# A change to a kernel

A Trainium2 kernel in raw Bass. Each change is traced through the code before it is run; then its result is given, and at the end why.

## The inputs

From the reference program:

~~~python
kernel_name = 'mk_sandwich_d1_jaxref_r2_48c96b'
~~~

The reference program's inputs, by name, type and shape:

~~~text
L0_attn_r: float32 [8, 2048, 512]
L0_attn_B_re: float32 [64]
L0_attn_B_im: float32 [64]
L0_attn_C_re: float32 [512, 64]
L0_attn_C_im: float32 [512, 64]
L0_attn_P_re: float32 [64]
L0_attn_P_im: float32 [64]
L0_attn_Q_re: float32 [64]
L0_attn_Q_im: float32 [64]
L0_attn_diag_re: float32 [64]
L0_attn_diag_im: float32 [64]
L0_attn_step: float32 [1]
L0_attn_D: float32 [1]
L0_ffn_wf: float32 [512, 512]
L0_ffn_uf: float32 [512, 512]
L0_ffn_bf: float32 [512]
L0_ffn_wi: float32 [512, 512]
L0_ffn_ui: float32 [512, 512]
L0_ffn_bi: float32 [512]
L0_ffn_wc: float32 [512, 512]
L0_ffn_uc: float32 [512, 512]
L0_ffn_bc: float32 [512]
L0_ffn_wo: float32 [512, 512]
L0_ffn_uo: float32 [512, 512]
L0_ffn_bo: float32 [512]
L0_ffn_in_c: float32 [512]
~~~

## The kernel

This version passes the check below. Parts that the changes do not touch are left out, as marked.

~~~python
import math
import numpy as np
import concourse.bass as bass
from concourse import mybir
from contextlib import ExitStack
F32 = mybir.dt.float32
F16 = mybir.dt.float16
I32 = mybir.dt.int32
ALU = mybir.AluOpType
ACT = mybir.ActivationFunctionType
AX = mybir.AxisListType
L, B, H, N = 2048, 8, 512, 64
NK = 16
G = 32
NG = H // G
EPS = 1e-5
WORDS = 53188
SM_PB = 0
SM_STEP = SM_PB + 8 * 65
# ... lines 20 to 25 left out
SM_ID = SM_SIN + 16
# ... lines 27 to 29 left out
SM_END = SM_MH + 1
# ... lines 31 to 34 left out
class Queue:
    def __init__(self):
        self.items = []
    def add(self, fn, wait=(), inc=None, by=1):
        self.items.append((fn, list(wait), inc, by))
        if inc is None:
            return None
        inc.n += by
        return (inc, inc.n)
    def hold(self, wait):
        self.items.append((None, list(wait), None, 0))
    def play(self, eng):
        seen = {}
        for fn, wait, inc, by in self.items:
            for t in wait:
# ... lines 50 to 52 left out
                if seen.get(s, 0) < v:
# ... lines 54 to 58 left out
            if inc is not None:
                ins.then_inc(inc.handle, by)
def s4_lstm_program(nc, x, xr, xg, wts, cst, small, four, out):
    ctx = ExitStack()
    with ctx:
        big = ctx.enter_context(nc.sbuf_tensor("big", [128, WORDS], F32))
        bank = [ctx.enter_context(nc.psum_tensor(f"bank{i}", [128, 512], F32)) for i in range(8)]
        kpad = nc.dram_tensor("kpad", (H, 256), F32, kind="Internal")
        yd = nc.dram_tensor("yd", (NG, 128, NK, B, G), F32, kind="Internal").ap()
        wd = nc.dram_tensor("wd", (8, 128, 2, 4, 512), F16, kind="Internal").ap()
        pe, act, dve, pool, sp = (Queue() for _ in range(5))
        sems = []
        def sem(name):
            s = Sem(ctx.enter_context(nc.semaphore(name)))
            sems.append(s)
            return s
        top = [0]
        def take(n):
            a = top[0]
            top[0] += n
            assert top[0] <= WORDS, top[0]
            return big[:, a:a + n]
        def copy(e, o, i):
            return e.tensor_copy(o, i)
# ... lines 83 to 86 left out
        sm = take(SM_END)
        invS = take(4)
        ident = sm[:, SM_ID:SM_ID + 128]
        one = sm[:, SM_ONE:SM_ONE + 128]
        mhalf = sm[:, SM_MH:SM_MH + 1]
        s_sm = sem("s_sm")
        t_sm = sp.add(lambda e: e.dma_start(sm, small), inc=s_sm, by=16)
        keep = top[0]
        C16 = take(512).bitcast(F16).rearrange("p (l h) -> p l h", l=2)
        Ak = take(8 * 128).bitcast(F16).rearrange("p (k l n) -> p k l n", k=8, l=2)
        Gm = take(128).bitcast(F16).rearrange("p (l n) -> p l n", l=2)
# ... lines 98 to 100 left out
        def rows16():
            return take(4096).bitcast(F16).rearrange("p (k l h b) -> p k l h b", k=16, l=2, h=G)
        def states():
            return take(15 * 256).bitcast(F16).rearrange("p (k l h b) -> p k l h b", k=15, l=2, h=G)
        def cols():
            return take(4096).bitcast(F16).rearrange("p (l h t) -> p l h t", l=2, h=G)
# ... lines 107 to 117 left out
        stg = [take(1024).rearrange("p (k h b) -> p k h b", k=4, h=G) for _ in range(3)]
# ... lines 119 to 123 left out
        Y = [take(4096).rearrange("p (k b h) -> p k b h", k=16, b=8) for _ in range(2)]
        win_at = top[0]
        win = take(2048)
        wout = take(2048).bitcast(F16).rearrange("p (l n) -> p l n", l=2)
# ... lines 128 to 130 left out
        s_cst, s_four, s_kp = sem("s_cst"), sem("s_four"), sem("s_kp")
        s_dv, s_pl, s_ac, s_pe = sem("s_dv"), sem("s_pl"), sem("s_ac"), sem("s_pe")
        s_x = [sem(f"s_x{i}") for i in range(3)]
        Fo = take(16 * 2 * 128).rearrange("p (k f s) -> p k f s", k=16, f=2)
        xt = [take(4096).rearrange("p (b h) -> p b h", b=8) for _ in range(3)]
        st6 = take(8 * 6 * 2).rearrange("p (i b s) -> p i b s", i=2, b=8)
        q1, q2, q3 = (take(1024).rearrange("p (k n) -> p k n", k=16) for _ in range(3))
# ... lines 138 to 142 left out
        Kh = Kw.bitcast(F16).rearrange("p (m s l) -> p m s l", m=4, l=2)
# ... lines 144 to 149 left out
        EE = [take(256).rearrange("p (a n) -> p a n", a=2) for _ in range(2)]
# ... lines 151 to 160 left out
        def load_x(k):
            w = t_stat[k - 3] if k >= 3 else []
            t_x[k] = sp.add(lambda e: e.dma_start(xt[k % 3], xv[k]), wait=w, inc=s_x[k % 3], by=16)
        load_x(0)
        t_cst = sp.add(lambda e: e.dma_start(Cst, cst), inc=s_cst, by=16)
        load_x(1)
        t_four = sp.add(lambda e: e.dma_start(Fo, four), inc=s_four, by=16)
# ... lines 168 to 171 left out
        def tt(o, a, b, op):
            return lambda e: e.tensor_tensor(o, a, b, op)
        def ts(o, a, s1, op0, s2=None, op1=None):
            if op1 is None:
                return lambda e: e.tensor_scalar(o, a, s1, None, op0)
            return lambda e: e.tensor_scalar(o, a, s1, s2, op0, op1)
        PB = sm[:, SM_PB:SM_PB + 520].rearrange("p (r n) -> p r n", r=8)
# ... lines 179 to 182 left out
        cosl = sm[:, SM_COS:SM_COS + 16]
        sinl = sm[:, SM_SIN:SM_SIN + 16]
        dmod = sm[:, SM_DM:SM_DM + 64]
        MUL, ADD, SUB = ALU.mult, ALU.add, ALU.subtract
# ... lines 187 to 195 left out
        C(ts(tau, sm[:, SM_STEP:SM_STEP + 1], 1e-6, ALU.max), t_sm)
# ... lines 197 to 205 left out
        def denom():
# ... lines 207 to 211 left out
            t2_ = D(tt(di, bc(s2, 64), q2, SUB))
            t = A(lambda e: e.activation(q3, di, ACT.Square), t2_)
            freq["sq"] = t
        def rec():
            D(tt(q1, q1, q3, ADD), freq["sq"])
# ... lines 217 to 223 left out
        C(ts(a_, a_, -1.0, MUL, 1.0, ADD))
        C(tt(t1, a_, a_, MUL))
        C(tt(t2, b_, b_, MUL))
        C(tt(den, t1, t2, ADD))
# ... lines 228 to 232 left out
        def cmul(E_, orr, oi, ar, ai, br_, bi_, w1, w2):
            E_(tt(w1, ar, br_, MUL))
            E_(tt(w2, ai, bi_, MUL))
            E_(tt(orr, w1, w2, SUB))
            E_(tt(w1, ar, bi_, MUL))
            E_(tt(w2, ai, br_, MUL))
            return E_(tt(oi, w1, w2, ADD))
# ... lines 240 to 243 left out
        C(lambda e: e.tensor_reduce(sg[0], row(t1), AX.X, ADD), e=1)
        C(lambda e: e.tensor_reduce(sg[1], row(t2), AX.X, ADD), e=1)
        C(ts(sg[0], sg[0], ht, MUL, 1.0, ADD))
# ... lines 247 to 249 left out
        C(tt(sg[2], sg[2], sg[3], ADD))
# ... lines 251 to 257 left out
        C(tt(Tr, t1, t2, SUB))
        C(ts(t1, HQr, sg[5], MUL))
        C(ts(t2, HQi, sg[4], MUL))
        C(tt(Ti, t1, t2, ADD))
# ... lines 262 to 267 left out
        C(tt(w1, w2, w1, SUB))
        C(ts(w2, dmod, sg[6], MUL))
        C(tt(er, w1, w2, ADD))
        C(ts(w1, row(Ti), col(HPr), MUL))
        C(ts(w2, row(Tr), col(HPi), MUL))
        C(tt(w1, w1, w2, ADD))
        C(ts(w2, dmod, sg[7], MUL))
        C(tt(ei, w2, w1, SUB))
        E0 = EE[0][:, 0, :]
        C(lambda e: copy(e, E0[0:64, 0:64], er[0:64, :]))
        C(lambda e: e.tensor_scalar(E0[0:64, 64:128], ei[0:64, :], -1.0, None, MUL))
        C(lambda e: copy(e, E0[64:128, 0:64], ei[64:128, :]))
        t_E = C(lambda e: copy(e, E0[64:128, 64:128], er[64:128, :]))
        t_neg = C(lambda e: e.tensor_scalar(Cst[64:128, :], Cst[64:128, :], -1.0, None, MUL), t_cst)
        t_ak, t_sq = {}, {}
        def power(k, E):
            D(tt(As[:, k, :], E, ident, ADD))
            t = D(ts(As[:, k, :], As[:, k, :], 64.0, MUL))
            P(lambda e: copy(e, Ak[:, k, 0, :], As[:, k, :]), t)
            t_ak[k] = P(tt(Ak[:, k, 1, :], As[:, k, :], Ak[:, k, 0, :], SUB))
        def turn_first():
            t_sq["t"] = pe.add(lambda e: e.transpose(bank[4][:, 0:128], E0, ident), wait=[t_E, t_sm], inc=s_pe)
        def square_pe(k):
            if k == 0:
                t_sq[0] = D(lambda e: copy(e, EE[0][:, 1, :], bank[4][:, 0:128]), t_sq["t"], t_E)
            cur, bk = EE[k % 2], bank[4 + k % 2]
            pe.add(lambda e: e.matmul(bk[:, 0:128], cur[:, 1, :], cur[:, 0, :], start=True, stop=True), wait=[t_sq[k]])
            t_sq[k, "p"] = pe.add(lambda e: e.matmul(bk[:, 128:256], cur[:, 0, :], cur[:, 1, :], start=True, stop=True), inc=s_pe)
            power(k, cur[:, 0, :])
        def square(k):
            cur, nxt, bk = EE[k % 2], EE[(k + 1) % 2], bank[4 + k % 2]
            ps = bk[:, 0:256].rearrange("p (a n) -> p a n", a=2)
            t_sq[k + 1] = D(lambda e: e.scalar_tensor_tensor(nxt, cur, 2.0, ps, MUL, ADD), t_sq[k, "p"])
# ... lines 301 to 304 left out
        def factors():
            cmul(C, QBr, QBi, Qr, Qi, Br, Bi, rr[20], rr[21])
            cmul(C, QPr, QPi, Qr, Qi, Pr, Pi, rr[20], rr[21])
            for o_, (wr, wi) in enumerate(((QBr, QBi), (QPr, QPi))):
                C(lambda e, o_=o_, wr=wr: copy(e, CF[0:64, 2 * o_:2 * o_ + 1], col(wr)[0:64]))
                C(lambda e, o_=o_, wi=wi: copy(e, CF[0:64, 2 * o_ + 1:2 * o_ + 2], col(wi)[0:64]))
                C(lambda e, o_=o_, wi=wi: copy(e, CF[64:128, 2 * o_:2 * o_ + 1], col(wi)[64:128]))
                C(lambda e, o_=o_, wr=wr: e.tensor_scalar(CF[64:128, 2 * o_ + 1:2 * o_ + 2], col(wr)[64:128], -1.0, None, MUL))
            freq["CF"] = chain[0]
            for o_, (wr, wi) in enumerate(((Br, Bi), (Pr, Pi))):
# ... lines 315 to 321 left out
                for f, (p_, q_) in enumerate(((a, b), (c, a))):
# ... lines 323 to 325 left out
        def turn_E():
            freq["ET"] = []
            for q in range(4):
                bk = bank[6 + q % 2]
                for c in range(4):
                    t = pe.add(lambda e, q=q, c=c, bk=bk: e.transpose(bk[:, c * 128:(c + 1) * 128], EL[:, 4 * q + c, :], ident),
                               wait=[freq["E"], *freq["ET"][q - 2:q - 1 if q >= 2 else 0]], inc=s_pe)
                freq["ET"].append(A(lambda e, q=q, bk=bk: e.activation(
                    ET[:, 4 * q:4 * q + 4, :], bk[:, :].rearrange("p (k n) -> p k n", k=4), ACT.Copy), t))
        def inverse(o_, src, ticks):
            bk = bank[6 + o_]
            for k in range(16):
                t = pe.add(lambda e, k=k: e.matmul(bk[:, 0:256], src[:, k, :], Fo[:, k].rearrange("p f s -> p (f s)"), start=(k == 0), stop=(k == 15)),
                           wait=[*ticks, *freq["ET"], t_four], inc=s_pe if k == 15 else None)
            freq["o", o_] = t
        def inverse_out(o_):
            bk, t = bank[6 + o_], freq["o", o_]
            freq["O", o_] = A(lambda e: e.activation(OE[:, o_].rearrange("p f s -> p (f s)"), bk[:, 0:256], ACT.Copy), t)
# ... lines 344 to 348 left out
        def kappa2():
            t = freq["sums"]
            k10r, k10i, k11r, k11i, n1, n2, n3, n4, n5, kr, ki = (kap[:, r, :] for r in range(2, 13))
            src = bank[7][:, 0:64].rearrange("p (k c) -> p c k", c=4)
            for r, k_ in enumerate((k10r, k10i, k11r, k11i)):
                freq["ksum"] = D(tt(k_, src[:, r, :], cosl, MUL), t)
            D(ts(k11r, k11r, 1.0, ADD))
            D(tt(n1, k11r, k11r, MUL))
            D(tt(n2, k11i, k11i, MUL))
            D(tt(n1, n1, n2, ADD))
# ... lines 359 to 361 left out
            D(tt(n2, n2, n3, ADD))
# ... lines 363 to 365 left out
            D(tt(n2, n2, n3, SUB))
            D(tt(ki, n2, n1, MUL))
        def kappa_E():
# ... lines 369 to 371 left out
            D(tt(KL[:, :, 0:64], q1, q2, ADD))
            D(tt(q1, bc(kr, 64), di, MUL))
            D(tt(q2, bc(ki, 64), dr, MUL))
            freq["K"] = D(tt(KL[:, :, 64:128], q1, q2, SUB))
        def vectors():
            four_ = [(o_, f) for o_ in range(2) for f in range(2)]
            for a, (o_, f) in enumerate(four_):
                t = pe.add(lambda e, a=a, o_=o_, f=f: e.matmul(bank[0][:, 0:128], LT[:, 2 * o_ + f, :], OE[:, o_, f, :], start=(a == 0), stop=(a == 3)),
                           wait=[freq["f"], freq["O", 0], freq["O", 1]], inc=s_pe if a == 3 else None)
            tv = A(lambda e: e.activation(V, bank[0][:, 0:128], ACT.Copy), t)
            for a, (o_, f) in enumerate(four_):
                t = pe.add(lambda e, a=a, o_=o_, f=f: e.matmul(bank[1][:, 0:128], OE[:, o_, f, :], LT[:, 2 * o_ + f, :], start=(a == 0), stop=(a == 3)),
                           inc=s_pe if a == 3 else None)
            freq["Gs"] = A(lambda e: e.activation(Gs, bank[1][:, 0:128], ACT.Copy), t)
# ... lines 386 to 391 left out
        def kernel_out():
            b6 = bank[6][:, :].rearrange("p (m s) -> p m s", m=4)
            D(lambda e: copy(e, Ks, b6), freq["k"])
            D(ts(Ks[:, :, 0:1], Ks[:, :, 0:1], sm[:, SM_D:SM_D + 1], ADD))
# ... lines 396 to 398 left out
            freq["m"] = pe.add(lambda e: e.transpose(bank[7][0:3, 0:128], dg[:, 0:3], ident), wait=[t, freq["O", 1]], inc=s_pe)
        def kernel_max():
# ... lines 401 to 404 left out
            t = D(ts(dg[0:3, 4:7], ident[0:3, 0:3], m3, MUL))
            freq["m"] = pe.add(lambda e: e.matmul(bank[7][:, 128:131], one[0:3, :], dg[0:3, 4:7], start=True, stop=True), wait=[t], inc=s_pe)
        def kernel_parts():
            v, rv, rk, y, m = (scale[:, c:c + 1] for c in (0, 3, 5, 6, 7))
            D(lambda e: copy(e, scale[:, 0:3], bank[7][:, 128:131]), freq["m"])
            D(lambda e: e.reciprocal(scale[:, 3:6], scale[:, 0:3]))
            D(ts(m, scale[:, 4:5], rv, MUL, 16.0, MUL))
            D(ts(rk, rk, 4096.0, MUL))
            D(tt(y, rk, m, ALU.min))
            freq["gs"] = D(lambda e: e.reciprocal(scale[:, 8:9], y))
            D(ts(m, y, v, MUL, 32.0, MUL))
            D(ts(Cst, Cst, m, MUL), freq["k"])
            D(lambda e: copy(e, C16[:, 0, :], Cst))
            freq["C"] = D(tt(C16[:, 1, :], Cst, C16[:, 0, :], SUB))
            D(ts(Gs, Gs, rv, MUL, 2.0, MUL), freq["Gs"])
            D(lambda e: copy(e, Gm[:, 0, :], Gs))
            freq["G"] = D(tt(Gm[:, 1, :], Gs, Gm[:, 0, :], SUB))
            D(ts(Ks, Ks, y, MUL))
            D(lambda e: copy(e, Kh[:, :, 127:255, 0], Ks), (s_pl, s_pl.n))
            t = D(tt(Kh[:, :, 127:255, 1], Ks, Kh[:, :, 127:255, 0], SUB))
            freq["kp"] = sp.add(lambda e: e.dma_start(kpad.ap().rearrange("(m p) s -> p m s", p=128), Kw.rearrange("p (m s) -> p m s", m=4)),
                                wait=[t], inc=s_kp, by=16)
# ... lines 427 to 433 stand in the diff
            def total(b):
                return A(lambda e: e.activation(waste, xt[k % 3][:, b, :], ACT.Copy, accum_out=sums[:, i, 0, b - NB:b - NB + 1]), t_x[k])
            def mean():
                A(lambda e: e.activation(sums[:, i, 1, 0:8 - NB], sums[:, i, 0, 0:8 - NB], ACT.Copy, scale=-1.0 / H))
                A(lambda e: e.activation(mvk[:, k, NB:8, 0], sums[:, i, 0, 0:8 - NB], ACT.Copy, scale=1.0 / H))
            def square_sum(b):
                return A(lambda e: e.activation(waste, xt[k % 3][:, b, :], ACT.Square, bias=sums[:, i, 1, b - NB:b - NB + 1],
# ... lines 441 to 455 stand in the diff
                for b in rest:
                    total(b)
                mean()
                for b in rest:
                    ta = square_sum(b)
            t_stat[k] = [t, ta]
            ta = A(lambda e: e.activation(mvk[:, k, NB:8, 1], sums[:, i, 2, 0:8 - NB], ACT.Copy, scale=1.0 / H))
            for b in range(NB):
                t_aggr[k] = dve.add(lambda e, b=b: e.bn_aggr(mvk[:, k, b, :], st6[:, i, b, :]), wait=[t], inc=s_dv)
            P(ts(mvk[:, k, :, 1], mvk[:, k, :, 1], EPS, ADD), t_aggr[k], ta)
            t_mv[k] = P(tt(mvk[:, k, :, 1], mvk[:, k, :, 1], mhalf.to_broadcast([128, 8]), ALU.pow), t_sm)
        s_w, s_wd, s_wm, s_wp, s_wa, s_wl = (sem(n) for n in ("s_w", "s_wd", "s_wm", "s_wp", "s_wa", "s_wl"))
        t_w, t_wst, p1 = {}, {}, {}
        wbank = bank[7]
        def weight_tasks(n):
            g, i = n // 4, n % 4
            m = 2 * g + i % 2
            def load():
                t_w[n] = sp.add(lambda e: e.dma_start(win, wts[m]), wait=[t_w[n - 1, "used"]] if n else p1["end"], inc=s_w, by=16)
            VW = lambda fn, *w: dve.add(fn, wait=[(s_wm, s_wm.n), *w], inc=s_wm)
            def most(f):
                t_w[n, "used"] = VW(lambda e: e.tensor_reduce(mx[:, 2 + 4 * i + f:3 + 4 * i + f], win[:, 512 * f:512 * f + 512], AX.X, ALU.max,
# ... lines 478 to 480 left out
            def turn():
                t_w["p"] = pe.add(lambda e: e.transpose(wbank[0:1, 0:128], mx[:, 0:1], ident), wait=[t_w["m"], t_sm], inc=s_wp)
# ... lines 483 to 487 left out
            def most4():
                VW(lambda e: copy(e, scl[:, 0, g:g + 1], wbank[:, 0:1]), t_w["p"])
# ... lines 490 to 492 left out
            def cut(f):
                part = slice(512 * f, 512 * f + 512)
                t_w["h", f] = act.add(lambda e: e.activation(wout[:, 0, part], win[:, part], ACT.Copy, scale=scl[:, 1, g:g + 1]),
                                      wait=[t_w[n], t_w[g, "s"], t_wst.get("last")], inc=s_wa)
            def cut2(f):
                part = slice(512 * f, 512 * f + 512)
                t = dve.add(lambda e: e.scalar_tensor_tensor(wout[:, 1, part], win[:, part], scl[:, 1, g:g + 1], wout[:, 0, part], MUL, SUB),
                            wait=[t_w["h", f], t_wst.get("last")], inc=s_wl)
                t_w[n, "used"] = t
                if f == 3:
                    t_wst[m] = t_wst["last"] = sp.add(lambda e: e.dma_start(wd[m].rearrange("p l k o -> p l (k o)"), wout), wait=[t, t_w["h", f]], inc=s_wd, by=16)
# ... lines 504 to 507 left out
        def weights_at(i):
            at = []
            if i == 1:
                at += zip((-1, 2, 2, 3, 3), weight_tasks(0))
                at += zip((4, 8, 8, 9, 9, 11, 12, 13, 14, 15), weight_tasks(1))
            elif i < 16:
                at += zip((-1, 4, 6, 8, 10, 11, 12, 13, 14, 15) if i % 4 < 2 else (-1, 5, 7, 9, 11, 6, 8, 10, 12), weight_tasks(i))
            return {j: [f for a, f in at if a == j] for j in range(-1, 16)}
        s_u = [sem(f"s_u{i}") for i in range(3)]
        s_T = [sem(f"s_T{i}") for i in range(3)]
        s_y = [sem(f"s_y{i}") for i in range(2)]
        s_un, s_st, s_xe, s_mm, s_me, s_cv, s_gl, s_uh, s_ul, s_xh = (
            sem(n) for n in ("s_un", "s_st", "s_xe", "s_mm", "s_me", "s_cv", "s_gl", "s_uh", "s_ul", "s_xh"))
        t_u, t_un, t_uh, t_nm, t_T, t_cv, t_gl, t_xe, t_me, t_y = {}, {}, {}, {}, {}, {}, {}, {}, {}, {}
        bS, bM, bC = bank[0:2], bank[2:4], bank[4:7]
        NC = len(bC)
        def load_u(g, q):
            n = 4 * g + q
            if g < NG:
                t_u[n] = sp.add(lambda e: e.dma_start(stg[n % 3], xg[g][:, 1024 * q:1024 * q + 1024].rearrange("s (k h b) -> s k h b", k=4, h=G)),
                                wait=[t_un.get(n - 3)], inc=s_u[n % 3], by=16)
        def load_T(g, f):
            n = 2 * g + f
            w = [t_cv[(n - 3) // 2][16 * ((n - 3) % 2) + 15]] if n >= 3 else p1["end"] if n else []
            src = bass.AP(kpad, (g * G + 16 * f) * 256, [[1, 128], [256, 16], [1, 128]])
            t_T[n] = sp.add(lambda e: e.dma_start(T[n % 3], src), wait=[*w, freq["kp"]], inc=s_T[n % 3], by=16)
        def norm(g, q):
            n = 4 * g + q
            ug = stg[n % 3]
            st = lambda r: mvk[:, 4 * q:4 * q + 4, :, r].unsqueeze(2).to_broadcast([128, 4, G, 8])
            eng, s_n = (dve, s_ul) if n == 3 else (pool, s_un)
            t = eng.add(lambda e: e.tensor_tensor(ug, ug, st(0), SUB), wait=[t_u[n], t_mv[4 * q + 3]], inc=s_n)
            t_nm[n] = eng.add(lambda e: e.tensor_tensor(ug, ug, st(1), MUL), wait=[t], inc=s_n)
        def part_u(n, l, f):
            g, q = divmod(n, 4)
            hi, lo = (u[g % 3][:, 4 * q + 2 * f:4 * q + 2 * f + 2, c] for c in range(2))
            src = stg[n % 3][:, 2 * f:2 * f + 2]
            if l == 0:
                t_uh[n, f] = act.add(lambda e: e.activation(hi, src, ACT.Copy), wait=[t_nm[n], *([t_cv[g - 3][-1]] if g >= 3 else [])], inc=s_uh)
            else:
                t_un[n] = dve.add(tt(lo, src, hi, SUB), wait=[t_uh[n, f]], inc=s_ul)
# ... lines 549 to 552 left out
        def cut_out(o, hi, lo, ticks):
            t = act.add(lambda e: e.activation(hi, o, ACT.Copy, scale=BACK), wait=ticks, inc=s_xh)
            return dve.add(lambda e: e.scalar_tensor_tensor(lo, o, BACK, hi, MUL, SUB), wait=[t], inc=s_xe)
        def state_in(g, k):
            n = 15 * g + k
            o = bS[n % 2][:, 0:256]
            for a, (lw, lx) in enumerate(parts):
                t_st[n] = pe.add(lambda e, a=a, lw=lw, lx=lx: e.matmul(o, Gm[:, lw, :], u[g % 3][:, k, lx].rearrange("p h b -> p (h b)"), start=(a == 0), stop=(k == 0 and a == 2)),
                                 wait=[t_un[4 * g + k // 4], t_sb.get(n - 2), freq["G"]], inc=s_st if a == 2 else None)
        def state(g, k):
# ... lines 563 to 566 left out
            if k:
                for a, (lw, lx) in enumerate(parts):
# ... lines 569 to 572 left out
        def outm(g, i):
# ... lines 574 to 578 left out
            lo = 0 if k < 0 else w
            o = bM[n % 2][:, 0:(h1 - h0) * w].rearrange("p (h t) -> p h t", t=w)
            for a, (lw, lx) in enumerate(parts):
                r = C16[:, lx, g * G:(g + 1) * G].unsqueeze(2) if k < 0 else Mg[:, lx, h0:h1, 0:w]
                need = [t_mb.get(n - 2), freq["C"], t_ak[max(k, 0)]] + ([t_me[g, k - 1]] if k >= 0 else [])
                t = pe.add(lambda e, a=a, lw=lw, r=r: e.matmul(o, Ak[:, max(k, 0), lw, :], r, start=(a == 0), stop=(a == 2)), wait=need, inc=s_mm if a == 2 else None)
            t_mb[n] = t_me[g, k] = cut_out(o, Mg[:, 0, h0:h1, lo:lo + w], Mg[:, 1, h0:h1, lo:lo + w], [t] + ([t_cv[g - 2][-1]] if g >= 2 else []))
        def conv(g, h):
            q, bk = h % 4, bC[n_bank[0] % NC]
            w = [t_T[2 * g + h // 16], *(t_un[4 * g + p] for p in range(4)), t_xe[g, 14], t_me[g, 6]] + ([t_cb.get(n_bank[0] - NC)] if q == 0 else [])
            o = bk[:, q * 128:(q + 1) * 128].rearrange("p (k b) -> p k b", b=8)
            Th = T[(2 * g + h // 16) % 3].rearrange("p h t -> p (h t)").bitcast(F16).rearrange("p (h t l) -> p h t l", h=16, l=2)
            for a, (lw, lx) in enumerate(parts):
                pe.add(lambda e, a=a, lw=lw, lx=lx: e.matmul(o, Th[:, h % 16, :, lw], u[g % 3][:, :, lx, h, :], start=(a == 0), stop=False), wait=w)
            for a, (lw, lx) in enumerate(parts):
                t = pe.add(lambda e, a=a, lw=lw, lx=lx: e.matmul(o[:, 1:16], M[g % 2][:, lw, h, :], X[g % 2][:, :, lx, h, :], start=False, stop=(a == 2)),
                           inc=s_cv if a == 2 else None)
            t_cv.setdefault(g, []).append(t)
            if q == 3:
                w = [t] + ([t_y[g - 2]] if g >= 2 else [])
                oy = Y[g % 2].rearrange("p k b h -> p (k b) h")[:, :, h - 3:h + 1]
                t_cb[n_bank[0]] = t_gl[g] = act.add(
                    lambda e: e.activation(oy, bk[:, :].rearrange("p (h c) -> p c h", h=4), ACT.Gelu, scale=scale[:, 8:9]), wait=[*w, freq["gs"]], inc=s_gl)
                n_bank[0] += 1
        def store_y(g):
            t_y[g] = sp.add(lambda e: e.dma_start(yd[g], Y[g % 2]), wait=[t_gl[g]], inc=s_y[g % 2], by=16)
        t_W = {}
        w_at = [u1_at, stg_at, u1_at + 2048, win_at, conv0 + 4096, conv0 + 6144, conv0, conv0 + 2048]
        W = [big[:, a:a + 2048].bitcast(F16).rearrange("p (l k o) -> p l k o", l=2, k=4) for a in w_at]
        s_W = [sem(f"s_W{n}") for n in range(8)]
        def load_W(n, tick):
            t_W[n] = sp.add(lambda e: e.dma_start(W[n], wd[n]), wait=[tick, t_wst[n]], inc=s_W[n], by=16)
        load_x(2)
        for q in range(3):
            load_u(0, q)
        factors()
        turn_E()
        todo = {2: lambda: inverse(0, EL, []), 3: lambda: (turn_first(), square_pe(0)), 4: lambda: (square(0), kappa(), inverse_out(0)),
# ... lines 617 to 622 stand in the diff
                load_x(k + 3)
            if k in todo:
                todo[k]()
            if k % 4 == 3:
                norm(0, k // 4)
            if k in (6, 9, 13, 15):
                q = (6, 9, 13, 15).index(k)
# ... lines 630 to 652 stand in the diff
        p1["end"] = [(q, q.n) for q in (s_dv, s_pl, s_ac, s_pe, s_kp, s_four, *s_x)]
        for q in (pe, act, dve, pool):
            q.hold(p1["end"])
        counts = [3] * 5 + [1] * 7 + [3, 3, 2, 2]
        turn_of = [range(sum(counts[:j]), sum(counts[:j + 1])) for j in range(16)]
        state_in(1, 0)
        for i in range(1, NG + 1):
            tasks = weights_at(i)
            for f in tasks[-1]:
                f()
            if i == 1:
                load_T(0, 1)
            if i < NG:
                load_T(i, 0)
            if i == NG - 1:
                load_W(0, t_cv[NG - 3][-1])
                load_W(2, t_cv[NG - 3][-1])
                load_W(1, t_un[4 * NG - 1])
            if i == NG:
                load_W(3, t_w[15, "used"])
            for j in range(16):
                if i < NG and j < 15:
# ... lines 675 to 681 left out
                elif i + 1 < NG and j == 15:
                    state_in(i + 1, 0)
                for what in cuts_at.get((i, j), ()):
                    cut_u(*what)
                if j == 5 and 2 <= i < NG:
                    store_y(i - 2)
                if j == 9 and i < NG:
                    load_T(i, 1)
                for f in tasks[j]:
                    f()
        R, R1 = 11, 12
        now = [(s, s.n) for s in sems if s.n and s not in s_W]
        now_pe = [(s, v) for s, v in now if s not in (s_sm, s_cst, s_four, s_kp, s_w, s_wd, *s_x, *s_u, *s_T, *s_y)]
        free = [(m0_at, t0_at), (x0_at, x0_at + 3840), (keep, m0_at), (t0_at, x0_at), (stg_at + 2048, conv0), (x1_at, y0_at), (y0_at, win_at),
                (win_at + 2048, WORDS)]
        def take(n):
            for f, (a, b) in enumerate(free):
                if b - a >= n:
                    free[f] = (a + n, b)
                    return big[:, a:a + n]
            raise AssertionError(free)
        yt = [take(1024).rearrange("p (g b h) -> p g b h", g=NG, b=2) for _ in range(2)]
# ... lines 704 to 710 stand in the diff
        cf = take(1024).rearrange("p (m t) -> p m t", m=4)
# ... lines 712 to 719 stand in the diff
        bias = sm[:, SM_BIAS:SM_BIAS + 12].rearrange("p (g m) -> p g m", g=3)
        in_c = sm[:, SM_INC:SM_INC + 4]
        bo = sm[:, SM_BO:SM_BO + 512]
        bG = [(bank[0], bank[1]), (bank[2], bank[3])]
# ... lines 724 to 735 stand in the diff
                b = i % 8
                src = x[b, 256 * j:256 * j + 256, :].rearrange("(c s) h -> s c h", c=2)
                t_xl[i] = sp.add(lambda e, i=i, src=src: e.dma_start(x1[i % R1], src), wait=[t_hres.get(i - R1), t_cv[NG - 2][-1]], inc=s_xl[i % R1], by=16)
        def load_y(q, c):
            j, b0 = q // 4, 2 * (q % 4)
            src = yd[:, :, 2 * j + c, b0:b0 + 2, :].rearrange("g t b h -> t g b h")
            n = 2 * q + c
            if q == 0:
                sp.add(lambda e: e.dma_start(yt[n][:, 0:NG - 2], src[:, 0:NG - 2]), wait=[t_y[NG - 4], t_y[NG - 3], t_cv[NG - 2][-1]], inc=s_yl[n], by=16)
                for g in (NG - 2, NG - 1):
                    t_yl[n] = V1(lambda e, g=g: copy(e, yt[n][:, g], Y[g % 2][:, c, 0:2, :]), t_gl[g], (s_yl[n], s_yl[n].n))
                return
            t_yl[n] = sp.add(lambda e: e.dma_start(yt[n % 2], src), wait=[t_y2.get(n - 2)], inc=s_yl[n % 2], by=16)
        def rsqrt(v, tick):
            t = pool.add(ts(v, v, EPS, ADD), wait=[tick], inc=s_rs)
            return pool.add(tt(v, v, mhalf, ALU.pow), wait=[t], inc=s_rs)
        t_r1, t_r2 = {}, {}
# ... lines 753 to 778 stand in the diff
            th = act.add(lambda e: e.activation(hi, ps, ACT.Copy), wait=[t, t_h.get(i - R)], inc=s_hi)
            t_lo[n] = t_lo[i, c, "x"] = dve.add(tt(lo, ps, hi, SUB), wait=[th], inc=s_lo)
        t_c, t_ga, t_cg = {}, {}, {}
        def xpart(i, m):
            src, b = x2T[i % R], i % 8
            bk = bG[m % 2]
            w = [t_lo[i, 0, "x"], t_lo[i, 1, "x"], *t_ga.get((i * 4 + m) - 2, [])]
            for g in range(3):
                o = bk[g // 2][:, (g % 2) * 256:(g % 2) * 256 + 256]
                for n, (kt, (lw, lx)) in enumerate((kt, p) for kt in range(4) for p in parts):
                    last = b == 0 and n == 11
                    t = pe.add(lambda e, g=g, o=o, kt=kt, lw=lw, lx=lx, n=n, last=last: e.matmul(
                        o, W[2 * g][:, lw, kt, m * 128:(m + 1) * 128], src[:, lx, kt, :],
                        start=(n == 0 and g != 1), stop=last, skip_group_check=True),
                        wait=[*w, t_W[2 * g]], inc=s_gm if last else None)
                if b == 0:
                    t_cg[i, m, g] = t
        def cpart(i, m):
            src = cb[(i - 1) % 2]
            bk = bG[m % 2]
            for g in range(3):
                o = bk[g // 2][:, (g % 2) * 256:(g % 2) * 256 + 256]
                for n, (kt, (lw, lx)) in enumerate((kt, p) for kt in range(4) for p in parts):
                    t = pe.add(lambda e, g=g, o=o, kt=kt, lw=lw, lx=lx, n=n: e.matmul(
                        o, W[2 * g + 1][:, lw, kt, m * 128:(m + 1) * 128], src[:, lx, kt, :],
                        start=False, stop=(n == 11), skip_group_check=True),
                        wait=[t_c[i - 1, kt], t_W[2 * g + 1]], inc=s_gm if n == 11 else None)
                t_cg[i, m, g] = t
        def gates(i, m):
            b, par = i % 8, m % 2
            gb, bk = gt[par], bG[par]
            tk = []
            for g in range(3):
                o = bk[g // 2][:, (g % 2) * 256:(g % 2) * 256 + 256]
                bs = (bias0 if b == 0 else bias)[:, g, m:m + 1]
                f = ACT.Tanh if g == 2 else ACT.Sigmoid
                tk.append(act.add(lambda e, g=g, o=o, bs=bs, f=f: e.activation(gb[:, g, :], o, f, bias=bs, scale=inv[g]),
                                  wait=[t_cg[i, m, max(g, 1)], t_b0, t_c.get((i * 4 + m - 2, "f"))], inc=s_ga))
            t_ga[i * 4 + m] = tk
            add = lambda fn, *w: dve.add(fn, wait=[(s_c, s_c.n), *w], inc=s_c)
# ... lines 819 to 823 left out
            t_c[i * 4 + m, "f"] = add(tt(cf[:, m, :], gb[:, 0, :], gb[:, 1, :], ADD))
            hi, lo = (cb[i % 2][:, l, m, :] for l in range(2))
            add(lambda e: copy(e, hi, cf[:, m, :]), t_h.get(("cu", i // 8 - 1)))
            t_c[i, m] = add(tt(lo, cf[:, m, :], hi, SUB))
        t_b0 = None
        D2 = lambda fn, *w: dve.add(fn, wait=[(s_b0, s_b0.n), *w], inc=s_b0)
        def first_bias():
            t = t_in
            for g in range(3):
                for m in range(4):
                    o = bank[6][:, g * 4 + m:g * 4 + m + 1]
                    for n, (kt, (lw, lx)) in enumerate((kt, p) for kt in range(4) for p in parts):
                        tm = pe.add(lambda e, g=g, m=m, o=o, kt=kt, lw=lw, lx=lx, n=n: e.matmul(
                            o, W[2 * g + 1][:, lw, kt, m * 128:(m + 1) * 128], inc16[:, lx, kt:kt + 1], start=(n == 0), stop=(n == 11)),
                            wait=[t, t_W[2 * g + 1]], inc=s_hm if n == 11 else None)
            for g in range(3):
                t = D2(lambda e, g=g: e.scalar_tensor_tensor(bias0[:, g, :], bank[6][:, g * 4:g * 4 + 4], inv[g], bias[:, g, :], MUL, ADD), tm)
            return t
        n_h, n_o = [0], [0]
        t_hb, t_hp, t_ho = {}, {}, {}
        def last_state(j):
            src = cb[(8 * j + 7) % 2]
            for c in range(2):
                n = n_h[0]
                n_h[0] += 1
                bk = bH[n % 2]
                for a, (kt, (lw, lx)) in enumerate((kt, p) for kt in range(4) for p in parts):
                    t = pe.add(lambda e, bk=bk, c=c, a=a, kt=kt, lw=lw, lx=lx: e.matmul(
                        bk[:, :], src[:, lx, kt, c * 128:(c + 1) * 128], W[7][:, lw, kt, :], start=(a == 0), stop=(a == 11)),
                        wait=[t_c[8 * j + 7, kt], t_W[7], t_hb.get(n - 2), t_b0], inc=s_hm if a == 11 else None)
                t_hb[n] = dve.add(lambda e, bk=bk, c=c: e.scalar_tensor_tensor(cu[:, c, :], bk[:, :], inv[3], bo, MUL, ADD), wait=[t], inc=s_hd)
            t_h["cu", j] = t
        def V2(fn, *w):
            return dve.add(fn, wait=[(s_hv, s_hv.n), *w], inc=s_hv)
        def head_mm(i, c):
            n = n_h[0]
# ... lines 860 to 889 stand in the diff
                    turns[at + d].insert(0, lambda f=f, c=c, bi=bi, n=n: f(q, c, bi, n))
            return [lambda tk=tk: [f() for f in tk] for tk in turns]
        def first_unit(bi, some):
            for f in some:
                for c in range(2):
                    f(0, c, bi, 2 * bi + c)
        NU = 32
# ... lines 897 to 902 stand in the diff
        load_y(0, 1)
        load_W(5, t_cv[NG - 2][-1])
        load_W(4, t_cv[NG - 2][-1])
# ... lines 906 to 915 stand in the diff
        def next_unit(q):
            load_unit(q)
            load_y(q, 0)
            load_y(q, 1)
            return unit_tasks(q)
        def head(j, n):
            if n < 16:
                heads.append(head_mm(8 * j + n // 2, n % 2))
            if 1 <= n <= 16:
                head_stat(*heads[-1 if n == 16 else -2])
            if n >= 2:
                head_out(*heads.pop(0))
        for j in range(8):
            todo = []
            for b in range(8):
                i = 8 * j + b
                xpart(i, 0)
                xpart(i, 1)
                if b % 2 == 0 and i // 2 + 1 < NU:
                    todo = next_unit(i // 2 + 1)
                for m in range(4):
                    if m >= 2:
                        xpart(i, m)
                    if b:
                        cpart(i, m)
                    gates(i, m)
                    if j and b == m == 0:
                        last_state(j - 1)
# ... lines 944 to 950 stand in the diff
                    for _ in range(2 if i == 1 else 1 if i or m >= 2 else 0):
                        if todo:
                            todo.pop(0)()
        last_state(7)
        for n in range(18):
            head(7, n)
        for q in (sp, act):
            q.hold([(s, s.n) for s in (*s_o, *s_y, s_wd, s_kp)])
        block = ctx.enter_context(nc.Block())
        @block.sync
        def _(e):
            sp.play(e)
        @block.scalar
        def _(e):
            act.play(e)
        @block.vector
        def _(e):
            dve.play(e)
        @block.gpsimd
        def _(e):
            pool.play(e)
        @block.tensor
        def _(e):
            pe.play(e)
_WN = ["wf", "uf", "wi", "ui", "wc", "uc", "wo", "uo"]
def kernel(**inputs):
# ... lines 977 to 987 left out
    for r, n in enumerate(names):
        v = a["L0_attn_" + n]
        small[:, SM_PB + 65 * r:SM_PB + 65 * r + 64] = v[None, :]
        small[:, SM_PB + 65 * r + 64] = np.concatenate([v, v])
    small[:, SM_STEP] = a["L0_attn_step"][0]
    small[:, SM_D] = a["L0_attn_D"][0]
    for g, n in enumerate(["bf", "bi", "bc"]):
# ... lines 995 to 1013 left out
    for name, arr in (("x", x), ("xr", xr), ("xg", xg), ("wts", wts), ("cst", cst), ("small", small), ("four", four)):
        arrays[name] = arr
        args.append(nc.dram_tensor(name, arr.shape, _mybir.dt.from_np(arr.dtype), kind="ExternalInput").ap())
# ... lines 1017 to 1020 left out
~~~

## The check

Each version is built for the chip and then run in the instruction-level simulator with its race detector on. The run must end, and the outputs must be finite and agree with the reference within bounds. A version can fail by a data race, a semaphore race, a deadlock, NaN or inf, wrong values, a read of memory that it has not written, or a refusal by the build. The simulator fills memory that was never written with NaN and refuses most reads of bytes that still belong to an earlier tile.

## Change 1, to the kernel above

~~~diff
--- before.py
+++ after.py
@@ -427,7 +427,7 @@
         mvk = mv.rearrange("p (k b) s -> p k b s", b=8)
         t_aggr, t_mv = {}, {}
         def stats(k, between=None):
-            i, NB = k % 2, 6 if between else 5
+            i, NB = k % 2, 5
             rest = range(NB, 8)
             def row(b):
                 return dve.add(lambda e: e.bn_stats(st6[:, i, b, :], xt[k % 3][:, b, :]), wait=[t_x[k], t_aggr.get(k - 2)], inc=s_dv)
@@ -441,15 +441,16 @@
                                                 accum_out=sums[:, i, 2, b - NB:b - NB + 1]))
             for b in range(NB):
                 t = row(b)
-                if between and b % 2:
+                if between and b in (1, 3, 4):
                     if b == 3:
                         mean()
-                    if b == 5:
+                        square_sum(5)
+                    if b == 4:
                         square_sum(6)
-                    between(b // 2)
+                    between(b // 2 if b < 4 else 2)
                     if b == 1:
-                        total(6)
-                        total(7)
+                        for r in rest:
+                            total(r)
             if between:
                 ta = square_sum(7)
             else:
@@ -617,6 +618,7 @@
                 5: lambda: (square(1), kappa2(), kappa_E()), 6: lambda: (square(2), inverse(1, KL, [freq["K"]])), 7: lambda: square(3),
                 8: lambda: (square(4), inverse_out(1)), 9: lambda: (square(5), vectors()), 10: lambda: (square(6), kernel_out()),
                 11: lambda: (kernel_max(), kernel_parts())}
+        order = ((0, 0), (1, 0), (0, 1), (1, 1))
         for k in range(16):
             stats(k, (lambda b, j=3 * (k - 12): (state_in(0, j + b), state(0, j + b), outm(0, j + b))) if k >= 12 else None)
             if k + 3 < 16:
@@ -630,23 +632,28 @@
                 for l, f in ((0, 0), (0, 1), (1, 0), (1, 1)):
                     part_u(q, l, f)
                 load_u(*divmod(q + 3, 4))
+            if k in (10, 14):
+                norm(1, k // 4 - 2)
+            if k == 13:
+                for l, f in order:
+                    part_u(4, l, f)
+                load_u(1, 3)
         for j in range(12, 15):
             state_in(0, j)
             state(0, j)
         load_T(0, 0)
-        for q in range(3):
-            norm(1, q)
+        norm(1, 2)
+        norm(1, 3)
         def cut_u(n, l, f):
             if n < 4 * NG:
                 part_u(n, l, f)
             if l and f and n + 3 < 4 * NG:
                 load_u(*divmod(n + 3, 4))
                 norm(*divmod(n + 3, 4))
-        order = ((0, 0), (1, 0), (0, 1), (1, 1))
         for l, f in order:
-            cut_u(4, l, f)
+            cut_u(5, l, f)
         cuts = [(i, 4 * q + r, 4 * i + 4 + q, *order[r]) for i in range(2, NG) for q in range(4) for r in range(4)]
-        cuts += [(1, j + d, 5 + q, l, f) for q, j in enumerate((0, 2, 4, 8, 10, 12, 14)) for d, l, f in ((0, 0, 0), (0, 0, 1), (1, 1, 0), (1, 1, 1))]
+        cuts += [(1, j + d, 6 + q, l, f) for q, j in enumerate((2, 4, 8, 10, 12, 14)) for d, l, f in ((0, 0, 0), (0, 0, 1), (1, 1, 0), (1, 1, 1))]
         cuts_at = {}
         for i, j, *what in cuts:
             cuts_at.setdefault((i, j), []).append(what)
@@ -704,7 +711,9 @@
         x2T = [take(1024).bitcast(F16).rearrange("p (l k t) -> p l k t", l=2, k=4) for _ in range(2)]
         x1 = [take(1024).rearrange("p (c h) -> p c h", c=2) for _ in range(2)]
         x2 = [take(512) for _ in range(2)]
-        stt_ = [take(8) for _ in range(4)]
+        id16 = take(64).bitcast(F16)
+        stt_ = [take(8) for _ in range(5)]
+        x16 = [a.bitcast(F16).rearrange("p (l h) -> p l h", l=2) for a in (take(512), sm[:, SM_PB:SM_PB + 512])]
         inc16 = take(4).bitcast(F16).rearrange("p (l m) -> p l m", l=2)
         x2T += [take(1024).bitcast(F16).rearrange("p (l k t) -> p l k t", l=2, k=4) for _ in range(R - 2)]
         x1 += [take(1024).rearrange("p (c h) -> p c h", c=2) for _ in range(R1 - 2)]
@@ -712,8 +721,7 @@
         cb = [take(1024).bitcast(F16).rearrange("p (l m t) -> p l m t", l=2, m=4) for _ in range(2)]
         gt = [take(768).rearrange("p (g t) -> p g t", g=3) for _ in range(2)]
         cu = take(1024).rearrange("p (c o) -> p c o", c=2)
-        hp = [take(512) for _ in range(3)]
-        ho = [take(512) for _ in range(2)]
+        hp = [take(512) for _ in range(4)]
         sth = [take(8) for _ in range(3)]
         bias0 = take(12).rearrange("p (g m) -> p g m", g=3)
         inv = [invS[:, g:g + 1] for g in range(4)]
@@ -724,12 +732,12 @@
         bT, bH = bank[4:6], bank[6:8]
         s_xl = [sem(f"s_xl{i}") for i in range(R1)]
         s_yl = [sem(f"s_yl{i}") for i in range(2)]
-        s_o = [sem(f"s_o{i}") for i in range(2)]
-        (s_pr, s_tp, s_hi, s_lo, s_gm, s_ga, s_c, s_b0, s_hm, s_hd, s_th, s_hv, s_rs) = (
-            sem(n) for n in ("s_pr", "s_tp", "s_hi", "s_lo", "s_gm", "s_ga", "s_c", "s_b0", "s_hm", "s_hd", "s_th", "s_hv", "s_rs"))
+        s_o = [sem(f"s_o{i}") for i in range(4)]
+        (s_pr, s_tp, s_hi, s_lo, s_gm, s_ga, s_c, s_b0, s_hm, s_hd, s_th, s_hv, s_rs, s_xc, s_xd) = (
+            sem(n) for n in ("s_pr", "s_tp", "s_hi", "s_lo", "s_gm", "s_ga", "s_c", "s_b0", "s_hm", "s_hd", "s_th", "s_hv", "s_rs", "s_xc", "s_xd"))
         t_xl, t_yl, t_x1, t_x2, t_tp, t_hi, t_lo, t_y2 = {}, {}, {}, {}, {}, {}, {}, {}
         t_h, t_hres = {}, {}
-        t_tb = {}
+        t_tb, t_cut = {}, {}
         def load_unit(q):
             j = q // 4
             for i in (2 * q, 2 * q + 1):
@@ -753,26 +761,31 @@
         def V1(fn, *w):
             return dve.add(fn, wait=[(s_pr, s_pr.n), *w], inc=s_pr)
         def prep_stat(q, c, bi, n):
-            st, k = stt_[n % 4], 2 * q + c
-            V1(lambda e: e.bn_stats(st[:, 0:6], yt[k % 2][:, :, bi, :]), t_yl[k], t_r2.get(n - 4))
+            st, k = stt_[n % 5], 2 * q + c
+            V1(lambda e: e.bn_stats(st[:, 0:6], yt[k % 2][:, :, bi, :]), t_yl[k], t_r2.get(n - 5))
             t_r1[n] = rsqrt(st[:, 7:8], V1(lambda e: e.bn_aggr(st[:, 6:8], st[:, 0:6])))
         def prep_add(q, c, bi, n):
-            i, k, st, x2k = 2 * q + bi, 2 * q + c, stt_[n % 4], x2[n % 2]
+            i, k, st, x2k = 2 * q + bi, 2 * q + c, stt_[n % 5], x2[n % 2]
             xs = x1[i % R1][:, c, :]
             t_y2[k] = V1(lambda e: e.tensor_scalar(x2k.rearrange("p (g h) -> p g h", g=NG), yt[k % 2][:, :, bi, :],
-                                                   st[:, 6:7], st[:, 7:8], SUB, MUL), t_r1[n], t_tb.get(n - 2))
+                                                   st[:, 6:7], st[:, 7:8], SUB, MUL), t_r1[n], t_cut.get(n - 2))
             t_x1[i, c] = V1(tt(xs, xs, x2k, ADD), t_xl[i])
             V1(lambda e: e.bn_stats(st[:, 0:6], xs))
             t_r2[n] = rsqrt(st[:, 7:8], V1(lambda e: e.bn_aggr(st[:, 6:8], st[:, 0:6])))
         def prep_norm(q, c, bi, n):
-            i, st = 2 * q + bi, stt_[n % 4]
+            i, st = 2 * q + bi, stt_[n % 5]
             t_x2[n] = V1(ts(x2[n % 2], x1[i % R1][:, c, :], st[:, 6:7], SUB, st[:, 7:8], MUL), t_r2[n])
+        def prep_cut(q, c, bi, n):
+            hi, lo = (x16[n % 2][:, l, :] for l in range(2))
+            th = act.add(lambda e: e.activation(hi, x2[n % 2], ACT.Copy), wait=[t_x2[n], t_tb.get(n - 2)], inc=s_xc)
+            t_cut[n] = pool.add(tt(lo, x2[n % 2], hi, SUB), wait=[th], inc=s_xd)
         def prep_turn(q, c, bi, n):
             i = 2 * q + bi
-            bk, x2k, dst = bT[n % 2], x2[n % 2], x2T[i % R]
+            bk, dst = bT[n % 2], x2T[i % R]
             for kt in range(4):
-                t = pe.add(lambda e, kt=kt: e.transpose(bk[:, kt * 128:(kt + 1) * 128], x2k[:, kt * 128:(kt + 1) * 128], ident),
-                           wait=[t_x2[n], t_lo.get(n - 2)], inc=s_tp if kt == 3 else None)
+                for l in range(2):
+                    t = pe.add(lambda e, kt=kt, l=l: e.matmul(bk[:, kt * 128:(kt + 1) * 128], x16[n % 2][:, l, kt * 128:(kt + 1) * 128], id16, start=(l == 0), stop=(l == 1)),
+                               wait=[t_cut[n], t_lo.get(n - 2), t_id], inc=s_tp if kt == 3 and l == 1 else None)
             t_tb[n] = t
             ps = bk[:, :].rearrange("p (k t) -> p k t", k=4)
             hi, lo = (dst[:, l, :, c * 128:(c + 1) * 128] for l in range(2))
@@ -860,30 +873,30 @@
             n_h[0] += 1
             o = n_o[0]
             n_o[0] += 1
-            bk, src, k = bH[n % 2], x2T[i % R], o % 3
+            bk, src, k = bH[n % 2], x2T[i % R], o % 4
             for a, (kt, (lw, lx)) in enumerate((kt, p) for kt in range(4) for p in parts):
                 t = pe.add(lambda e, a=a, kt=kt, lw=lw, lx=lx: e.matmul(
                     bk[:, :], src[:, lx, kt, c * 128:(c + 1) * 128], W[6][:, lw, kt, :], start=(a == 0), stop=(a == 11)),
                     wait=[t_W[6], t_hb.get(n - 2)], inc=s_hm if a == 11 else None)
             t_h[i] = t
             t = t_hb[n] = dve.add(lambda e: e.scalar_tensor_tensor(hp[k], bk[:, :], inv[3], cu[:, c, :], MUL, ADD),
-                                  wait=[t, (s_hd, s_hd.n), t_hp.get(o - 3)], inc=s_hd)
+                                  wait=[t, (s_hd, s_hd.n), t_ho.get(o - 4)], inc=s_hd)
             t_hp[o, "t"] = act.add(lambda e: e.activation(hp[k], hp[k], ACT.Tanh), wait=[t], inc=s_th)
             return i, c, o
         def head_stat(i, c, n):
             st = sth[n % 3]
-            V2(lambda e: e.bn_stats(st[:, 0:6], hp[n % 3]), t_hp[n, "t"])
+            V2(lambda e: e.bn_stats(st[:, 0:6], hp[n % 4]), t_hp[n, "t"])
             t_hp[n, "r"] = rsqrt(st[:, 7:8], V2(lambda e: e.bn_aggr(st[:, 6:8], st[:, 0:6])))
         def head_out(i, c, n):
-            j, b, k, st = i // 8, i % 8, n % 2, sth[n % 3]
-            t_hp[n] = V2(ts(ho[k], hp[n % 3], st[:, 6:7], SUB, st[:, 7:8], MUL), t_hp[n, "r"], t_ho.get(n - 2))
-            t = t_hres[i] = V2(tt(ho[k], ho[k], x1[i % R1][:, c, :], ADD), t_x1[i, c])
+            j, b, k, st = i // 8, i % 8, n % 4, sth[n % 3]
+            V2(ts(hp[k], hp[k], st[:, 6:7], SUB, st[:, 7:8], MUL), t_hp[n, "r"])
+            t = t_hres[i] = V2(tt(hp[k], hp[k], x1[i % R1][:, c, :], ADD), t_x1[i, c])
             dst = out[b, 256 * j + 128 * c:256 * j + 128 * c + 128, :]
-            t_ho[n] = sp.add(lambda e: e.dma_start(dst, ho[k]), wait=[t], inc=s_o[k], by=16)
-        stages = (prep_stat, prep_add, prep_norm, prep_turn)
+            t_ho[n] = sp.add(lambda e: e.dma_start(dst, hp[k]), wait=[t], inc=s_o[k], by=16)
+        stages = (prep_stat, prep_add, prep_norm, prep_cut, prep_turn)
         def unit_tasks(q):
             turns, turns_n = [[] for _ in range(8)], []
-            for at, (c, bi) in zip((0, 1, 3, 4), ((0, 0), (0, 1), (1, 0), (1, 1))):
+            for at, (c, bi) in zip((0, 1, 2, 3), ((0, 0), (0, 1), (1, 0), (1, 1))):
                 n = 4 * q + len(turns_n)
                 turns_n.append(n)
                 for d, f in enumerate(stages):
@@ -897,6 +910,7 @@
         for q in (act, dve, pool):
             q.hold([t_cv[NG - 2][-1]])
         D2(lambda e: copy(e, inc16[:, 0, :], in_c), t_sm)
+        t_id = D2(lambda e: copy(e, id16, ident))
         t_in = D2(tt(inc16[:, 1, :], in_c, inc16[:, 0, :], SUB))
         load_unit(0)
         load_y(0, 0)
@@ -906,10 +920,10 @@
         store_y(NG - 2)
         store_y(NG - 1)
         pe.hold(now_pe)
-        first_unit(0, stages[:3])
+        first_unit(0, stages[:4])
         t_b0 = first_bias()
-        first_unit(0, stages[3:])
-        first_unit(1, stages[:3])
+        first_unit(0, stages[4:])
+        first_unit(1, stages[:4])
         for q in (act, dve, pool, sp):
             q.hold([*now, t_y[NG - 2], t_y[NG - 1]])
         heads = []
@@ -944,7 +958,7 @@
                     if j and 4 * b + m < 18:
                         head(j - 1, 4 * b + m)
                     if i == 0 and m == 1:
-                        first_unit(1, stages[3:])
+                        first_unit(1, stages[4:])
                     if i == 0 and m == 3:
                         load_W(6, t_cv[NG - 1][-1])
                         load_W(7, t_cv[NG - 1][-1])
~~~

### Trace

**1. The hunks in order.**
- `stats`: `NB` is 5 for every k, and the `between` calls move to b = 1, 3, 4. Touches `sums`, `st6`, `mvk`.
- Phase 1 loop: `order` moves up; `norm(1, ...)` is added at k = 10 and 14, and `part_u(4, ...)` with `load_u(1, 3)` at k = 13. Then come `norm(1, 2)`, `norm(1, 3)`, `cut_u(5, ...)` and cuts from n = 6. Touches `stg`, `u[1]`, `s_u`, `s_un`, `s_uh`, `s_ul`.
- Phase 3 space: `id16`, a fifth `stt_`, and two `x16`, one on `sm[:, SM_PB:SM_PB + 512]`. `hp` goes to 4 and `ho` is dropped.
- Semaphores: four `s_o`, new `s_xc`, `s_xd`, a new dict `t_cut`.
- Preparation: `stt_[n % 5]`; `prep_add` waits on `t_cut.get(n - 2)` in place of `t_tb`; new `prep_cut`; `prep_turn` uses f16 matmuls into `bT`.
- Head: in place on `hp[n % 4]`, with `t_ho.get(o - 4)`.
- Unit schedule: offsets (0, 1, 3, 4) become (0, 1, 2, 3), with five stages.
- `t_id`, and new slices of `stages` for `first_unit`.

**2. `stats` with `between`.** At b = 1 `between(0)` runs, then totals 5, 6, 7. At b = 3 come `mean()`, `square_sum(5)`, `between(1)`. At b = 4 come `square_sum(6)`, `between(2)`, and after the loop `square_sum(7)`. Columns b - NB are 0, 1, 2, and every total precedes `mean()`. `bn_aggr` covers 0 to 4 and ScalarE fills 5 to 7. The last `t` is row 4 and `ta` is square sum 7, so `load_x` waits for both readers. This closes.

**3. Staging slots.** Loads 3 (k=6), 4 (k=9), 5 and 7 (k=13), 6 (k=15) and 8 (in `cut_u(5)`) each occur once. Load 7 uses `stg[1]` and waits on `t_un[4]`, set by the `part_u(4)` just before it. Load 6 waits on `t_un[3]`, load 8 on `t_un[5]`. `norm(1, 0)` at k = 10 follows load 4 and `t_mv[3]`; `norm(1, 1)` at k = 14 follows load 5 and `t_mv[7]`. No wait names something later on its own queue.

The main loop now cuts n = 6 to 11. `state_in(1, 8)` needs `t_un[6]`, made at j = 2 and 3. `state_in(2, 0)` at j = 15 needs `t_un[8]`, made at j = 8 and 9. The numbering holds.

**4. Does the earlier write to `u[1]` hit a phase 1 buffer?** The layout lines and the place where phase 1 begins are left out. The printed `w_at` and `free` entries suggest that `u1_at` lies outside `conv0` and what follows it. No overlap can be shown, so no fault is claimed here.

**5. Phase 3 space.** The X[0] range has 3840 words. `x1` takes 2048, `x2` 1024, `id16` 64, five `stt_` 40, `x16[0]` 512 and `inc16` 4: total 3692, leaving 148. Previously one `hp` of 512 could go in that range, with four 512-word buffers elsewhere; now four `hp` go elsewhere. `sth` and `bias0` need 36 words. This fits, provided the M[0] range holds `yt` and the first two `x2T`.

**6. New operands.** `prep_cut` runs on ScalarE and GpSimd, all in SBUF, so GpSimd does not touch PSUM. `prep_turn` multiplies f16 by f16 `id16` into fp32 PSUM, with start at l = 0 and stop at l = 1. Each kt pair finishes before the next start, so clearing the bank's bits does no harm: the Trainium skill's PSUM page says `first_mm` clears bits and not data. `id16` is written before `t_id`, which the matmuls wait on.

**7. Head.** `head_mm` for o waits on `t_ho.get(o - 4)`. `head_out(o - 2)` comes after `head_mm(o)`, so `head_out(o - 4)` was already added. `t_hres` is the in-place add, after the read of `x1`. The output DMA reads `hp[k]`, and each slot has its own semaphore. This closes.

**8. Is `t_cut[n - 2]` set when `prep_add(n)` looks it up?** The stages are stat, add, norm, cut, turn at d = 0 to 4. Each is placed by `turns[at + d].insert(0, ...)`, so within one turn the largest n runs first. For unit q = 1, n = 4, 5, 6, 7 at offsets 0 to 3:
- turn 2: stat(6), add(5), norm(4)
- turn 3: stat(7), add(6), norm(5), cut(4)
- turn 4: add(7), norm(6), cut(5), turn(4)

`prep_add(6)` needs `t_cut[4]`, but `prep_cut(4)` comes later in the same turn. The task list calls its functions in order, and `t_cut.get(n - 2)` is evaluated at that call, so it returns None. The same holds for add(7) and cut(5), and for every later unit. Under the old offsets, add(6) was at turn 4 and turn(4) at turn 3, so `t_tb.get` found its tick.

**9. Does anything else order these accesses?** `x2` still has two buffers, and 4 and 6 share `x2[0]`. `prep_norm(4)` writes it at turn 2. `prep_add(6)` writes it on VectorE, waiting only on `s_pr` and `t_r1[6]`, a GpSimd tick from stat(6). `prep_cut(4)` reads it on ScalarE, waiting on `t_x2[4]` (the older norm) and `t_tb.get(2)`; GpSimd reads it again after `th`.

Could ScalarE be held behind add(6), or VectorE behind cut(4)? The `gates` issued before turn 3 wait on earlier VectorE ticks, and `t_r1[6]` comes from GpSimd work queued before cut(4). Neither supplies the missing edge. The Trainium skill's overview says engines run in parallel and synchronize only through semaphores. The write and the ScalarE read are therefore unordered; if the write lands first, ScalarE cuts the wrong half-prepared rows.

**10. Does the first unit escape?** `first_unit` runs each stage for c = 0 and 1 before the next, and unit 0's second half starts after its first half's turns in DVE-relevant order: cut(0) and cut(1) precede add(2) and add(3). The tick exists there. The fault starts with the first `unit_tasks`.

**11. Weighing.** The staging, space and head changes close on the printed lines, with the layout of `u[1]` left unseen. The unit schedule loses the wait protecting `x2`, on every unit from q = 1. Wrong values could follow, but the unordered pair exists on every schedule and is met first by the race detector. The forecast is a data race on `x2` between `prep_add(n)` and `prep_cut(n - 2)`.

Verdict before the run: it fails with a data race (chance of passing: 5 in 100).

### Result

The version failed with a data race.

~~~text
RaceCondition: Single-core race (core 0)
WRITE(big) without proper synchronization with prior op READ(big) which is Activation instruction #898, but this WRITE is only synchronized with Activation instructions through #897.
Prior Instruction I-2643 : ACT Activation wait:S[s_pr]>=47 out=[dt.float16@big_set+33510:[[106376, 128], [1, 512]]] in=[dt.float32@big_set+15627:[[53188, 128], [1, 512]], 0, 1, 0] func=ActivationFunctionType.Copy  update:S[s_xc]++1
Current Instruction I-6905 : DVE TensorScalarPtr wait:S[s_rs]>=24 out=[dt.float32@big_set+15627:[[53188, 128], [1, 512]]] in=[dt.float32@big_set+4363:[[53188, 128], [64, 16], [1, 32]], dt.float32@big_set+16729:[[53188, 128], [1, 1]], dt.float32@big_set+16730:[[53188, 128], [1, 1]]] op0=AluOpType.subtract reverse0=False op1=AluOpType.mult reverse1=False apply_transpose=False is_tensor_scalar_addr=False is_scalar_tensor_tensor=False is_tensor_tensor_scan=False negate_second_output=False  update:S[s_pr]++1
~~~

## Trying a fix

Steps 8 and 9 found it. I-6905 is `prep_add(6)`, waiting `s_rs>=24`; I-2643 is `prep_cut(4)`, waiting `s_pr>=47`; both use `x2[0]` at 15627. Adding each turn's stages oldest first sets `t_cut[4]` before its lookup, keeping all five stages within eight turns.

~~~diff
--- before.py
+++ after.py
@@ -901,5 +901,5 @@
                 turns_n.append(n)
                 for d, f in enumerate(stages):
-                    turns[at + d].insert(0, lambda f=f, c=c, bi=bi, n=n: f(q, c, bi, n))
+                    turns[at + d].append(lambda f=f, c=c, bi=bi, n=n: f(q, c, bi, n))
             return [lambda tk=tk: [f() for f in tk] for tk in turns]
         def first_unit(bi, some):
~~~

Each turn now runs turn, cut, norm, add, stat in ascending n, so `prep_add(n)` finds `t_cut[n - 2]`. All other ticks come from earlier turns or earlier units, so no wait points forward and no deadlock arises. Counts and space stay as built. The remaining risk is a later fault in the head or in the reuse of `x16`, hidden because the run stopped early; the printed waits there close, so a pass is likely. Chance of passing: 89 in 100.

The patched version passed the check.

The run confirms that call order was the fault: the tick is recorded first and the wait is real, so this cures it, though the patched version was not run on a chip. No part of the change goes; `prep_add` gives up only the unsafe overlap with the cut. "Each turn now runs turn, cut, norm, add, stat" is false: a turn holds at most four. Nor do "all other ticks" come from turns: `t_xl` and `t_yl` come from loads.

## Why change 1 failed

The deciding rule is in the code: a tick must be recorded before it is looked up, since `.get` on a missing key gives None and the wait is dropped. The lines of `play` that would skip a None are left out, but the message bears this out: the write is not ordered after the cut's read. Before the change, turn(4) sat one turn ahead of add(6), so `t_tb.get(n - 2)` held a tick even with the larger n first. A chip is exposed too: the Trainium skill's architecture page calls unsynced access a real hazard. Not run on a chip.

The trace in hindsight. Step 8 decided it, and step 9 held in finding no edge between the write and the ScalarE read. Recounted: 3692 words and 148 left in step 5, the turn lists in step 8, loads and cuts in step 3. Step 4 rested on left-out layout lines, and step 5 on an assumed M[0] size. The patched version keeps the staging, space, `hp` and f16 transpose edits with only the `insert` line changed, so those doubts are settled for the simulator as a whole, though no run tested those hunks alone. Step 10's claim that the first unit escapes agrees with the message, whose pair lies in unit q = 1.

To carry over. When a software pipeline gains a stage or its start offsets move, list the tasks of one shared turn in call order and check that every `.get` lookup of an earlier item's tick runs after the task that records it. A missing key silently drops the wait, which is harmless only where there is no earlier item that shares the buffer or something else orders the pair.
